# A change to a kernel

A Trainium2 kernel in raw Bass. Each change is traced through the code before it is run; then its result is given, and at the end why.

## The inputs

From the reference program:

~~~python
kernel_name = 'mk_xattn_ffn_d2_seqx_r8_c8e7ea'
~~~

The reference program's inputs, by name, type and shape:

~~~text
x: float32 [8, 128, 256]
ctx_2048: float32 [8, 128, 256]
L0_xattn_ssm_kernel: float32 [16, 256]
L0_xattn_D: float32 [16]
L0_ffn_Wr: float32 [256, 8]
L0_ffn_Wg: float32 [8, 256, 256]
L0_ffn_Wu: float32 [8, 256, 256]
L0_ffn_Wd: float32 [8, 256, 256]
L1_xattn_theta_w: float32 [64, 128]
L1_xattn_theta_b: float32 [64]
L1_xattn_phi_w: float32 [64, 128]
L1_xattn_phi_b: float32 [64]
L1_xattn_g_w: float32 [64, 128]
L1_xattn_g_b: float32 [64]
L1_xattn_ln_gamma: float32 [64, 256]
L1_xattn_ln_beta: float32 [64, 256]
L1_xattn_out_w: float32 [128, 64]
L1_xattn_out_b: float32 [128]
L1_ffn_gate_w: float32 [32, 256]
L1_ffn_w11: float32 [32, 128, 256]
L1_ffn_w33: float32 [32, 128, 256]
L1_ffn_w22: float32 [32, 256, 128]
L1_ffn_sw1: float32 [256, 256]
L1_ffn_sw2: float32 [256, 256]
L1_ffn_sw3: float32 [256, 256]
~~~

## The kernel

This version passes the check below. Parts that the changes do not touch are left out, as marked.

~~~python
from contextlib import ExitStack
import concourse.bass as bass
from concourse import mybir
P = 128
B, S, D = 8, 128, 256
TOK = B * S
KB = D // P
HALF = TOK // 2
HEADS, HD = 16, 8
PAIRS = HD * HD
KPAD = P - 1 + D + 1
UP_W = 2 * D
LAT = 64
# ... lines 14 to 18 left out
EPS = 1e-5
CHUNK, TILES = 256, 2
# ... lines 21 to 30 left out
def build(nc, x_d, ctx_d, ctxr_d, filt_d, skip_d, wr_d, up0_d, down0_d, theta_d, theta_b_d, phi_d, phi_b_d, g_d, g_b_d,
# ... lines 32 to 39 left out
    with ExitStack() as stack:
        def sb(name, shape, dt=f32):
            return stack.enter_context(nc.sbuf_tensor(name, shape, dt))
        def sem(name):
            return stack.enter_context(nc.semaphore(name))
        x_sb = sb("x_sb", [P, B, D])
        h_sb = sb("h_sb", [P, B, D])
        ctx_sb = sb("ctx_sb", [P, B, D])
        ident = sb("ident", [P, P])
        filt_row = sb("filt_row", [HEADS, KPAD])
        skip_col = sb("skip_col", [HEADS, 1])
# ... lines 51 to 59 stand in the diff
        gate_sb = sb("gate_sb", [P, KB, E1])
# ... lines 61 to 92 left out
        before = sb("before", [P, P])
# ... lines 94 to 105 left out
        y_in = [h_sb[:], yT[:].rearrange("p k (b c) -> p (k b c)", b=B).rearrange("p (b d) -> p b d", b=B)]
# ... lines 107 to 112 left out
        gamma_sb = sb("gamma_sb", [LAT, D])
        beta_sb = sb("beta_sb", [LAT, D])
        outw_sb = sb("outw_sb", [LAT, P])
        outb_sb = sb("outb_sb", [P, 1])
        nmax = sb("nmax", [P, B, KB])
        psum_row = sb("psum_row", [P, B, KB])
        prec = sb("prec", [P, B, KB])
        tick = sb("tick", [1, 1])
        stats2 = sb("stats2", [LAT, B, 6])
        mv2 = sb("mv2", [LAT, B, 2])
        mean_all = sb("mean_all", [LAT, B])
# ... lines 124 to 134 stand in the diff
        ctxr_sb = scoped("ctxr_sb", [P, KB, B, P])
        toep = [scoped(f"toep{i}", [P, D]) for i in range(2)]
        kv = [scoped(f"kv{i}", [P, KB, B * PAIRS]) for i in range(2)]
# ... lines 138 to 144 stand in the diff
        probT = [scoped(f"probT{i}", [P, KB, D]) for i in range(2)]
        tx = scoped("tx", [LAT, B, D])
        scope.close()
        silu_g = [scoped(f"silu_g{i}", [P, HALF]) for i in range(2)]
        hid = [scoped(f"hid{i}", [P, HALF]) for i in range(2)]
        rowbuf = [scoped(f"rowbuf{i}", [P, TILES, ROW]) for i in range(4)]
        meta = [scoped(f"meta{i}", [P, TILES, 2]) for i in range(4)]
        place = [scoped(f"place{i}", [P, TILES], i32) for i in range(4)]
        xT_hi = [scoped(f"xT_hi{i}", [P, KB, TILES * P], f32r) for i in range(2)]
        xT_lo = [scoped(f"xT_lo{i}", [P, KB, TILES * P], f32r) for i in range(2)]
        y_sb = [scoped(f"y_sb{i}", [P, TILES, D]) for i in range(4)]
        bank = [stack.enter_context(nc.psum_tensor(f"bank{i}", [P, 512], f32)) for i in range(8)]
        x_in, filt_in, skip_in, ctx_in, par_in, rw_in = (sem(n) for n in (
            "x_in", "filt_in", "skip_in", "ctx_in", "par_in", "rw_in"))
        ctxr_in = sem("ctxr_in")
        filt_summed, filt_out = sem("filt_summed"), sem("filt_out")
# ... lines 161 to 167 stand in the diff
        hT_turned, hT_hi_made, hT_lo_made = sem("hT_turned"), sem("hT_hi_made"), sem("hT_lo_made")
        rw_hi_made, rw_split = sem("rw_hi_made"), sem("rw_split")
        lgT_done, lgT_copied, mask_made, ranked = sem("lgT_done"), sem("lgT_copied"), sem("mask_made"), sem("ranked")
        table_made, h_staged, slots_made, rows_sent = (sem(n) for n in (
            "table_made", "h_staged", "slots_made", "rows_sent"))
        rows_init, init_made, ids_made = sem("rows_init"), sem("init_made"), sem("ids_made")
        logits_done, act_gate_in, act_gate_out = sem("logits_done"), sem("act_gate_in"), sem("act_gate_out")
        y_in_done, y_in_used = [sem(f"y_in_done{i}") for i in range(2)], sem("y_in_used")
        s_up_in, s_w_hi, s_w_split, s_g_done, s_u_done, s_silu, s_hid, s_down, yT_copied, y_turned = (sem(n) for n in (
            "s_up_in", "s_w_hi", "s_w_split", "s_g_done", "s_u_done", "s_silu", "s_hid", "s_down", "yT_copied",
            "y_turned"))
        class Ffn:
            def __init__(self, n):
                self.up_in = [sem(f"up_in{n}_{i}") for i in range(4)]
                self.down_in = [sem(f"down_in{n}_{i}") for i in range(4)]
                self.rows_in = [sem(f"rows_in{n}_{i}") for i in range(4)]
                self.sent = [sem(f"sent{n}_{i}") for i in range(4)]
                (self.w_hi_made, self.w_split, self.xT_turned, self.x_hi_made, self.x_split, self.up_done,
                 self.silu_made, self.hid_made, self.down_done, self.y_made, self.ticked) = (
                    sem(f"{name}{n}") for name in (
                        "w_hi_made", "w_split", "xT_turned", "x_hi_made", "x_split", "up_done", "silu_made",
                        "hid_made", "down_done", "y_made", "ticked"))
        ffns = [Ffn(0), Ffn(1)]
        th_done, th_copied, ph_done, ph_copied, gx_done, gx_copied = (sem(n) for n in (
            "th_done", "th_copied", "ph_done", "ph_copied", "gx_done", "gx_copied"))
# ... lines 193 to 202 stand in the diff
        MAXT = [MAXC[n] * UPE[n] // 4 for n in range(2)]
# ... lines 204 to 211 left out
        def run_steps(eng, n, step, more):
# ... lines 213 to 216 left out
            with eng.Fori(peeled, more + (MINT[n] - 1)) as i:
# ... lines 218 to 223 left out
        def load_turns(eng, n):
# ... lines 225 to 230 stand in the diff
            sp.dma_start(filt_row[:], filt_d).then_inc(filt_in, 16)
# ... lines 232 to 244 left out
            def empty_rows(chunk, count):
                sp.dma_start(rows_v[:, bass.ds(chunk * TILES, count * TILES)],
                             empty[:].unsqueeze(1).to_broadcast([P, count * TILES, ROW])).then_inc(rows_init, 16)
# ... lines 248 to 255 left out
            for n in range(2):
# ... lines 257 to 263 left out
                turns, more = load_turns(sp, n)
# ... lines 265 to 268 left out
                rows = rows_s.rearrange("(c t p) w -> c p t w", t=TILES, p=P)
# ... lines 270 to 277 left out
                def load(dst, src, done):
                    sp.dma_start(dst[:], src).then_inc(done, 16)
# ... lines 280 to 310 left out
                for slot in range(4 // upe):
                    sp.wait_ge(f.sent[slot], 32 * turns)
# ... lines 313 to 318 left out
            for q in range(4):
                sp.wait_ge(x_added, X_END - 3 + q)
                sp.dma_start(out_d.rearrange("b s d -> s b d")[:, 2 * q:2 * q + 2], x_sb[:, 2 * q:2 * q + 2])\
# ... lines 322 to 324 left out
        def _(pool):
# ... lines 326 to 328 left out
                                    pattern=[[-1, P]], channel_multiplier=1).then_inc(ident_made, 1)
# ... lines 330 to 335 stand in the diff
                    rows = ctxr_sb[:, blk].rearrange("p b (h j) -> p b h j", j=HD)[:, :, bass.ds(h, 1), :]\
                        .rearrange("p b o j -> p b (o j)")
                    k = rows.unsqueeze(3).to_broadcast([P, B, HD, HD])
                    v = rows.unsqueeze(2).to_broadcast([P, B, HD, HD])
                    last = nc.gpsimd.tensor_tensor(
                        kv[slot][:, blk].rearrange("p (b i j) -> p b i j", i=HD, j=HD), k, v, ALU.mult)
# ... lines 342 to 344 left out
            with pool.Fori(1, HEADS // 2) as i:
                for slot in range(2):
                    pool.wait_ge(conv_done, 2 * i + slot - 1)
# ... lines 348 to 354 stand in the diff
                                    pattern=[[1, E1], [-1, E1]], channel_multiplier=0)
# ... lines 356 to 359 left out
            nc.gpsimd.memset(staged[:, :, :, D + 2:ROW], 0.0)
# ... lines 361 to 366 stand in the diff
                    for b in range(B):
# ... lines 368 to 372 left out
                turns, more = load_turns(pool, n)
                def send(i, r, ahead):
# ... lines 375 to 380 left out
                    nc.gpsimd.tensor_tensor(tick[:], ident[0:1, 0:1], ident[0:1, 0:1], ALU.mult).then_inc(f.ticked, 1)
# ... lines 382 to 388 left out
                        send(i, r, -1)
# ... lines 390 to 403 stand in the diff
            act.dma_start(wr_sb[:], wr_d.rearrange("(k p) e -> p k e", p=P)).then_inc(rw_in, 16)
            act.dma_start(gate_sb[:], gate_d.rearrange("(k p) e -> p k e", p=P)).then_inc(rw_in, 16)
            for dst, src in ((theta_sb[:], theta_d), (phi_sb[:], phi_d), (gw_sb[:], g_d), (theta_b[:], theta_b_d),
                             (phi_b[:], phi_b_d), (g_b[:], g_b_d.partition_broadcast(P)),
# ... lines 408 to 417 stand in the diff
            for c in range(4):
                act.wait_ge(q_turned, c + 1)
                for blk in range(KB):
                    src = bank[c][:].rearrange("p (b k h i) -> p k b h i", b=2, k=KB, i=HD)[:, blk]
                    dst = qT[:, blk].rearrange("p h (b i) -> p b h i", i=HD)[:, 2 * c:2 * c + 2]
                    last = nc.scalar.activation(dst, src, ACT.Copy)
# ... lines 424 to 430 stand in the diff
                    nc.scalar.activation(hT_hi[:, k, half * HALF:(half + 1) * HALF], bank[c][:], ACT.Copy)\
# ... lines 432 to 436 left out
                if n == 0:
                    act.wait_ge(act_gate_in, 1)
                    nc.scalar.activation(ex[:], ex[:], ACT.Exp).then_inc(act_gate_out, 1)
# ... lines 440 to 442 left out
                for b in range(B):
                    nc.scalar.activation(staged[:, b, 0:TOPK[n], 0:D],
                                         h_sb[:, b].unsqueeze(1).to_broadcast([P, TOPK[n], D]), ACT.Copy)\
# ... lines 446 to 458 left out
                turns, more = load_turns(act, n)
# ... lines 460 to 469 left out
                def take_y(i, r, ahead):
# ... lines 471 to 474 left out
                    for t in range(TILES):
                        last = nc.scalar.activation(y_sb[slot][:, t], bank[4 + slot % 2][:, t * D:(t + 1) * D],
                                                    ACT.Copy, scale=meta[slot][:, t, 0:1])
# ... lines 478 to 490 left out
                take_y(turns, 0, -1)
# ... lines 492 to 494 left out
                for c in range(4):
# ... lines 496 to 502 stand in the diff
                                         ACT.Identity, bias=phi_b[:]).then_inc(ph_copied, 1)
                def exps(b):
                    act.wait_ge(max_made, b + 1)
# ... lines 506 to 513 stand in the diff
                    if b >= 2:
                        act.wait_ge(tx_done, b - 1)
                    nc.scalar.activation(probT[b % 2][:].rearrange("p k t -> p (k t)"), bank[6 + b % 2][:], ACT.Copy)\
                        .then_inc(pT_copied, 1)
# ... lines 518 to 523 stand in the diff
                        exps(b + 1)
                    copy_pT(b)
# ... lines 526 to 541 stand in the diff
            def link(ins):
# ... lines 543 to 554 stand in the diff
                link(last)
                for b in range(B):
# ... lines 557 to 567 stand in the diff
                    dst = x_sb[:, 2 * c:2 * c + 2].rearrange("p b d -> p (b d)")
                    ins = nc.vector.tensor_tensor(dst, dst, bank[first_bank + c][:], ALU.add)
                    ins.then_inc(x_added, 1)
            dve.wait_ge(filt_in, 32)
            nc.vector.tensor_tensor(filt_row[:, P - 1:P], filt_row[:, P - 1:P], skip_col[:], ALU.add)\
                .then_inc(filt_summed, 1)
            dve.wait_ge(x_in, 16)
            layer_norm(0)
            nc.vector.memset(logit[:, :, E0:2 * E0], LOWEST)
            for i in range(2):
                nc.vector.memset(rank[i][:, :, 0:16], 0.0)
                nc.vector.memset(cum[i][:, 0:4, :], 0.0)
            nc.vector.memset(gmax[:, :, GROUPS:2 * GROUPS], PAD)
            nc.vector.memset(allowed[:, :, E1:E1 + 8], PAD).then_inc(dve_consts, 1)
            for n, w in enumerate((wr_sb, gate_sb)):
                dve.wait_ge(rw_hi_made, n + 1)
                e = EXPERTS[n]
                nc.vector.tensor_tensor(rw[n][:, :, e:2 * e], w[:], rw[n][:, :, 0:e].bitcast(f32), ALU.subtract)\
                    .then_inc(rw_split, 1)
            dve.wait_ge(q_copied, 4)
            def head(h, slot):
                dve.wait_ge(conv_done, h + 1)
                q = qT[:, :, bass.ds(h, 1), :].rearrange("p k o n -> p k (o n)").unsqueeze(3)\
                    .to_broadcast([P, KB, B * HD, HD])
                for blk in range(KB):
                    ins = nc.vector.tensor_tensor(
                        prod[slot][:, blk].rearrange("p (n j) -> p n j", j=HD),
                        bank[4 + 2 * slot + blk][:].rearrange("p (n j) -> p n j", j=HD), q[:, blk], ALU.mult)
# ... lines 596 to 599 left out
                nc.vector.tensor_reduce(o, prod[slot][:].rearrange("p k (b i j) -> p (k b) j i", i=HD, j=HD),
                                        AX.X, ALU.add).then_inc(head_done, 1)
            with dve.Fori(0, HEADS // 2) as i:
                for slot in range(2):
                    head(2 * i + slot, slot)
            add_banks(o_turned, 1, 0)
            for n in range(2):
                f, upe = ffns[n], UPE[n]
                dve.wait_ge(x_added, (X_ATT0, X_ATT1)[n])
                layer_norm(1 if n == 0 else 3)
                for c in range(4):
                    dve.wait_ge(hT_hi_made, 4 * n + c + 1)
                    half, k = c // 2, c % 2
                    cols = slice(half * HALF, (half + 1) * HALF)
                    nc.vector.tensor_tensor(hT_lo[:, k, cols], bank[c][:], hT_hi[:, k, cols].bitcast(f32),
                                            ALU.subtract).then_inc(hT_lo_made, 1)
                g = gates[n]
                if n == 0:
# ... lines 618 to 620 left out
                    link(nc.vector.tensor_tensor(logit[:, :, 0:E0], logit[:, :, 0:E0], lg[:, :, 1], ALU.add))
# ... lines 622 to 624 left out
                    nc.vector.tensor_tensor(ex[:], logit[:, :, 0:E0], top8[:, :, 0:1].to_broadcast([P, B, E0]),
                                            ALU.subtract).then_inc(act_gate_in, 1)
# ... lines 627 to 635 left out
                    link(nc.vector.scalar_tensor_tensor(out=g[:], in0=marked[:, :, 0:E0], scalar=-LOWEST, in1=ex[:],
                                                        op0=ALU.is_equal, op1=ALU.mult))
                    link(nc.vector.tensor_reduce(gsum[:], g[:], AX.X, ALU.add))
                    link(nc.vector.reciprocal(grec[:], gsum[:]))
                    link(nc.vector.tensor_tensor(g[:], g[:], grec[:].unsqueeze(2).to_broadcast([P, B, E0]), ALU.mult))
                else:
# ... lines 642 to 644 left out
                    nc.vector.tensor_tensor(score[:, :, 0:E1], score[:, :, 0:E1], lg[:, :, 1], ALU.add)\
# ... lines 646 to 660 left out
                    for bh in range(2):
                        bs = slice(4 * bh, 4 * bh + 4)
# ... lines 663 to 666 left out
                    for bh in range(2):
                        bs = slice(4 * bh, 4 * bh + 4)
# ... lines 669 to 699 left out
                dve.wait_ge(consts_made, 1)
# ... lines 701 to 722 left out
                for k in range(TOPK[n]):
                    for values, buf in ((sf, pick[0]), (g[:], pick[1])):
# ... lines 725 to 730 left out
                        else:
                            nc.vector.tensor_reduce(staged[:, :, k, D], pk, AX.X, ALU.add).then_inc(slots_made, 1)
# ... lines 733 to 760 left out
                turns, more = load_turns(dve, n)
                def low_parts(i, r, ahead):
                    c, first_unit, _, cslot, _ = chunk_of(n, i, r, ahead)
                    if first_unit:
# ... lines 765 to 769 left out
                        nc.vector.tensor_tensor(xT_lo[par][:].rearrange("p k c -> p (k c)"), bank[2 + par][:],
                                                xT_hi[par][:].rearrange("p k c -> p (k c)").bitcast(f32),
                                                ALU.subtract).then_inc(f.x_split, 1)
                    slot, _ = step_slot(i, r, ahead)
                    dve.wait_ge(f.w_hi_made, 4 * i + r + ahead + 1)
                    nc.vector.tensor_tensor(w_lo[slot % 2][:], up_raw[slot][:], w_hi[slot % 2][:].bitcast(f32),
                                            ALU.subtract).then_inc(f.w_split, 1)
                low_parts(0, 0, 0)
                low_parts(0, 1, 0)
                def step(i, r, first, last):
# ... lines 780 to 788 left out
                    if n == 0:
                        ins = nc.vector.scalar_tensor_tensor(out=out, in0=sg, scalar=SWIGLU_LIMIT, in1=up_v,
                                                             op0=ALU.min, op1=ALU.mult)
                    else:
                        ins = nc.vector.tensor_tensor(out, sg, up_v, ALU.mult)
                    ins.then_inc(f.hid_made, 1)
# ... lines 795 to 798 left out
                for k in range(TOPK[n]):
# ... lines 800 to 802 left out
                    if k < TOPK[n] - 1:
                        ins = nc.vector.tensor_tensor(x_sb[:], x_sb[:], y_in[k % 2], ALU.add)
                        ins.then_inc(y_in_used, 1)
                    else:
                        for c in range(4):
                            part = x_sb[:, 2 * c:2 * c + 2]
                            nc.vector.tensor_tensor(part, part, y_in[k % 2][:, 2 * c:2 * c + 2], ALU.add)\
                                .then_inc(x_added, 1)
# ... lines 811 to 817 stand in the diff
                    dve.wait_ge(gx_done, c + 1)
                    nc.vector.tensor_tensor(gx[:, 4 * c:4 * c + 4].rearrange("p b k l -> p (b k) l"),
                                            bank[c][:].rearrange("p (n l) -> p n l", l=LAT),
                                            g_b[:].unsqueeze(1).to_broadcast([P, 4 * KB, LAT]), ALU.add)\
# ... lines 822 to 828 stand in the diff
                    link(nc.vector.reciprocal(prec[:, b, :], psum_row[:, b, :]))
                    for t in range(KB):
                        last = nc.vector.tensor_scalar(prob[b % 2][:, t], prob[b % 2][:, t], prec[:, b, t:t + 1],
                                                       None, ALU.mult)
                    last.then_inc(prob_made, 1)
# ... lines 834 to 879 stand in the diff
                                               ident[:])
# ... lines 881 to 910 left out
            for n in range(2):
                f, ne, upe = ffns[n], EXPERTS[n], UPE[n]
                pe.wait_ge(x_added, (X_ATT0, X_ATT1)[n])
                for c in range(4):
# ... lines 915 to 921 stand in the diff
                pe.wait_ge(rw_split, n + 1)
                for half in range(2):
                    pe.wait_ge(hT_lo_made, 4 * n + 2 * half + 2)
                    cols = slice(half * HALF, (half + 1) * HALF)
# ... lines 926 to 936 left out
                def shared_up(q):
# ... lines 938 to 941 left out
                    cols = slice(half * HALF, (half + 1) * HALF)
                    for m, done in enumerate((s_g_done, s_u_done)):
                        for k in range(KB):
                            wc = slice((m * KB + k) * P, (m * KB + k + 1) * P)
                            last = three_passes(bank[4 + m][:], (w_hi[u][:, wc], w_lo[u][:, wc]),
                                                (hT_hi[:, k, cols], hT_lo[:, k, cols]), k == 0, k == KB - 1)
                        last.then_inc(done, 1)
# ... lines 949 to 956 left out
                pe.wait_ge(consts_made, 1)
# ... lines 958 to 961 left out
                if n == 1:
# ... lines 963 to 975 left out
                    pe.wait_ge(x_added, X_ATT1 + 4)
                turns, more = load_turns(pe, n)
# ... lines 978 to 988 left out
                def up(i, r, first):
# ... lines 990 to 993 left out
                    if not (first and r < 2):
                        pe.wait_ge(f.hid_made, s - 1)
                    par = cslot % 2
                    for m in range(2):
                        for k in range(KB):
                            wc = slice((m * KB + k) * P, (m * KB + k + 1) * P)
# ... lines 1000 to 1003 left out
                def down(i, r, ahead):
# ... lines 1005 to 1007 left out
                    pe.wait_ge(f.hid_made, s + 1)
# ... lines 1009 to 1030 left out
                down(turns, 0, -1)
                if n == 1:
# ... lines 1033 to 1045 stand in the diff
                pe.wait_ge(th_copied, 4)
                for b in range(B):
                    for k in range(KB):
                        col = ((b % 4) * KB + k) * LAT
                        last = nc.tensor.matmul(bank[b // 4][:, col:col + LAT], h_sb[:, b, k * P:(k + 1) * P],
                                                gw_sb[:], start=True, stop=True)
                    if b % 4 == 3:
# ... lines 1053 to 1063 stand in the diff
                    if b >= 2:
                        pe.wait_ge(pT_copied, b - 1)
                    for k in range(KB):
                        for t in range(KB):
                            col = k * D + t * P
                            last = nc.tensor.transpose(bank[6 + b % 2][:, col:col + P],
                                                       prob[b % 2][:, t, k * P:(k + 1) * P], ident[:])
# ... lines 1071 to 1102 stand in the diff
           L1_ffn_w33, L1_ffn_w22, L1_ffn_sw1, L1_ffn_sw2, L1_ffn_sw3):
# ... lines 1104 to 1145 left out
~~~

## The check

Each version is built for the chip and then run in the instruction-level simulator with its race detector on. The run must end, and the outputs must be finite and agree with the reference within bounds. A version can fail by a data race, a semaphore race, a deadlock, NaN or inf, wrong values, a read of memory that it has not written, or a refusal by the build. The simulator fills memory that was never written with NaN and refuses most reads of bytes that still belong to an earlier tile. The race detector takes semaphore waits and drains, with what follows from them, as order. Queue order serves between TensorE's matmuls and transposes, except in the row-tile case below; on another engine it does not order a compute instruction's write after an earlier compute instruction's read, whatever the distance. It also counts as data races, when nothing orders them, two engines on one PSUM bank and 32-partition quadrant, reads included; two matmuls from different row tiles of one tiling mode into one bank and quadrant; and two Pool instructions in which different Q7 cores both read or both write the same 16 partitions, the cores being counted from each operand's start partition. A wait on an engine's compute instruction covers its earlier compute instructions. Most reads of SBUF or PSUM bytes last written under another tensor's name are refused, padding included.

## Change 1, to the kernel above

~~~diff
--- before.py
+++ after.py
@@ -51,9 +51,9 @@
         stats = sb("stats", [P, B, 6])
         mv = sb("mv", [P, B, 2])
         veps = sb("veps", [P, B])
-        std = sb("std", [P, B])
         rstd = sb("rstd", [P, B])
-        nwt = sb("nwt", [P, B])
+        shift = sb("shift", [P, B])
+        minus_half = sb("minus_half", [P, 1])
         hT_hi = sb("hT_hi", [P, KB, TOK], f32r)
         hT_lo = sb("hT_lo", [P, KB, TOK], f32r)
         wr_sb = sb("wr_sb", [P, KB, E0])
@@ -124,11 +124,10 @@
         dev = sb("dev", [LAT, B])
         spread = sb("spread", [LAT, B])
         veps2 = sb("veps2", [LAT, B])
-        std2 = sb("std2", [LAT, B])
         rstd2 = sb("rstd2", [LAT, B])
-        nwt2 = sb("nwt2", [LAT, B])
         shift2 = sb("shift2", [LAT, B])
         avg = sb("avg", [LAT, LAT])
+        thT = sb("thT", [LAT, B, D])
         scope = stack.enter_context(ExitStack())
         def scoped(name, shape, dt=f32):
             return scope.enter_context(nc.sbuf_tensor(name, shape, dt))
@@ -138,7 +137,6 @@
         qT = scoped("qT", [P, KB, HEADS, B * HD])
         prod = [scoped(f"prod{i}", [P, KB, B * PAIRS]) for i in range(2)]
         scope.close()
-        thT = scoped("thT", [LAT, B, D])
         phT = scoped("phT", [LAT, B, D])
         gx = scoped("gx", [P, B, KB, LAT])
         prob = [scoped(f"prob{i}", [P, KB, D]) for i in range(2)]
@@ -161,7 +159,8 @@
         toep_in = [sem(f"toep_in{i}") for i in range(2)]
         ident_made, consts_made, dve_consts = sem("ident_made"), sem("consts_made"), sem("dve_consts")
         dve_step = sem("dve_step")
-        var_ready, std_ready, normed = sem("var_ready"), sem("std_ready"), sem("normed")
+        var_ready, rstd_ready, shift_ready = sem("var_ready"), sem("rstd_ready"), sem("shift_ready")
+        normed = [sem("normed_v"), sem("normed_a")]
         q_turned, q_copied = sem("q_turned"), sem("q_copied")
         kv_made, conv_done, prod_made, head_done = sem("kv_made"), sem("conv_done"), sem("prod_made"), sem("head_done")
         o_turned, x_added = sem("o_turned"), sem("x_added")
@@ -193,10 +192,10 @@
         sc_done, max_made, exp_made, prob_made, pT_turned, pT_copied, tx_done, tx_copied, tx_stats = (sem(n) for n in (
             "sc_done", "max_made", "exp_made", "prob_made", "pT_turned", "pT_copied", "tx_done", "tx_copied",
             "tx_stats"))
-        mean_in, mean_done, dev_in, dev_done, var2_ready, std2_ready, shift_made = (sem(n) for n in (
-            "mean_in", "mean_done", "dev_in", "dev_done", "var2_ready", "std2_ready", "shift_made"))
-        z_made, zg_made, zb_made, relu_made, w_done, ctx_added = (sem(n) for n in (
-            "z_made", "zg_made", "zb_made", "relu_made", "w_done", "ctx_added"))
+        mean_in, mean_done, dev_in, dev_done, var2_ready, rstd2_ready, shift_made = (sem(n) for n in (
+            "mean_in", "mean_done", "dev_in", "dev_done", "var2_ready", "rstd2_ready", "shift_made"))
+        z_made, zb_made, relu_made, w_done, ctx_added = (sem(n) for n in (
+            "z_made", "zb_made", "relu_made", "w_done", "ctx_added"))
         out_done = sem("out_done")
         block = stack.enter_context(nc.Block())
         up_d, down_d, y_s = [up0_d, up1_d], [down0_d, down1_d], [y0_s, y1_s]
@@ -225,6 +224,12 @@
             eng.wait_ge(table_made, n + 1)
             more = eng.value_load(more_i[n][0:1, 0:1], min_val=0, max_val=MAXT[n] - MINT[n])
             return more + MINT[n], more
+        def wait_normed(eng, k, batches):
+            eng.wait_ge(normed[0], 4 * k + min(batches, 4))
+            if batches > 4:
+                eng.wait_ge(normed[1], 4 * k + batches - 4)
+        SCORES = (4, 5, 0)
+        OUT = (2, 3, 4, 5)
         X_ATT0, X_FFN0, X_ATT1, X_END = 4, 8, 12, 20
         @block.sync
         def _(sp):
@@ -330,6 +335,13 @@
             nc.gpsimd.memset(empty[:], 0.0).then_inc(ids_made, 1)
             pool.wait_ge(ids_made, 1)
             nc.gpsimd.memset(empty[:, D + 1:D + 2].bitcast(i32), NOWHERE).then_inc(init_made, 1)
+            nc.gpsimd.memset(minus_half[:], -0.5).then_inc(ids_made, 1)
+            def power(k):
+                pool.wait_ge(var_ready, k + 1)
+                nc.gpsimd.tensor_tensor(rstd[:], veps[:], minus_half[:].to_broadcast([P, B]), ALU.pow)\
+                    .then_inc(rstd_ready, 1)
+            pool.wait_ge(ids_made, 2)
+            power(0)
             pool.wait_ge(ctxr_in, 32)
             def products(h, slot):
                 for blk in range(KB):
@@ -348,7 +360,7 @@
                     products(2 * i + slot, slot)
             nc.gpsimd.memset(ones[:], 1.0).then_inc(ids_made, 1)
             nc.gpsimd.memset(upto[:], 1.0).then_inc(ids_made, 1)
-            pool.wait_ge(ids_made, 3)
+            pool.wait_ge(ids_made, 4)
             nc.gpsimd.affine_select(out=before[:], in_=ones[:], compare_op=ALU.is_gt, fill=0.0, base=0,
                                     pattern=[[1, P]], channel_multiplier=-1)
             nc.gpsimd.affine_select(out=upto[:], in_=upto[:], compare_op=ALU.is_ge, fill=0.0, base=0,
@@ -361,6 +373,7 @@
             nc.gpsimd.memset(avg[:], 1.0 / LAT).then_inc(consts_made, 1)
             for n in range(2):
                 f = ffns[n]
+                power(1 if n == 0 else 3)
                 pool.wait_ge(rows_init, 16 * (HEADS // 2 + n * MAXC[1] // 8))
                 for k in range(TOPK[n]):
                     pool.wait_ge(slots_made, n * TOPK[0] + k + 1)
@@ -390,14 +403,15 @@
                 run_steps(pool, n, step, more)
                 send(turns, 0, -1)
                 if n == 0:
-                    pool.wait_ge(normed, 3 * B)
+                    power(2)
+                    wait_normed(pool, 2, B)
                     pool.wait_ge(ctx_in, 16)
                     nc.gpsimd.tensor_tensor(x_sb[:], x_sb[:], ctx_sb[:], ALU.add).then_inc(ctx_added, 1)
-                    for c in range(4):
-                        pool.wait_ge(zg_made, c + 1)
-                        chunk = tx[:, 2 * c:2 * c + 2]
-                        nc.gpsimd.tensor_tensor(chunk, chunk, beta_sb[:].unsqueeze(1).to_broadcast([LAT, 2, D]),
-                                                ALU.add).then_inc(zb_made, 1)
+                    for g in range(2):
+                        pool.wait_ge(var2_ready, g + 1)
+                        bs = slice(4 * g, 4 * g + 4)
+                        nc.gpsimd.tensor_tensor(rstd2[:, bs], veps2[:, bs], minus_half[0:LAT].to_broadcast([LAT, 4]),
+                                                ALU.pow).then_inc(rstd2_ready, 1)
         @block.scalar
         def _(act):
             act.dma_start(x_sb[:], x_d.rearrange("b s d -> s b d")).then_inc(x_in, 16)
@@ -408,10 +422,12 @@
                              (gamma_sb[:], gamma_d), (beta_sb[:], beta_d), (outw_sb[:], outw_d),
                              (outb_sb[:], outb_d)):
                 act.dma_start(dst, src).then_inc(par_in, 16)
-            def sqrt_of_var(k):
-                act.wait_ge(var_ready, k + 1)
-                nc.scalar.activation(std[:], veps[:], ACT.Sqrt).then_inc(std_ready, 1)
-            sqrt_of_var(0)
+            def normalise_half(k):
+                act.wait_ge(shift_ready, k + 1)
+                for b in range(B // 2, B):
+                    nc.scalar.activation(h_sb[:, b], x_sb[:, b], ACT.Identity, bias=shift[:, b:b + 1],
+                                         scale=rstd[:, b:b + 1]).then_inc(normed[1], 1)
+            normalise_half(0)
             act.wait_ge(rw_in, 32)
             for n, w in enumerate((wr_sb, gate_sb)):
                 nc.scalar.activation(rw[n][:, :, 0:EXPERTS[n]], w[:], ACT.Copy).then_inc(rw_hi_made, 1)
@@ -424,7 +440,7 @@
                 last.then_inc(q_copied, 1)
             for n in range(2):
                 f, ne = ffns[n], EXPERTS[n]
-                sqrt_of_var(1 if n == 0 else 3)
+                normalise_half(1 if n == 0 else 3)
                 for c in range(4):
                     act.wait_ge(hT_turned, 4 * n + c + 1)
                     half, k = c // 2, c % 2
@@ -496,7 +512,7 @@
                     act.wait_ge(th_done, c + 1)
                     nc.scalar.activation(thT[:, 2 * c:2 * c + 2].rearrange("p b t -> p (b t)"), bank[c][0:LAT, :],
                                          ACT.Identity, bias=theta_b[:]).then_inc(th_copied, 1)
-                sqrt_of_var(2)
+                normalise_half(2)
                 for c in range(4):
                     act.wait_ge(ph_done, c + 1)
                     nc.scalar.activation(phT[:, 2 * c:2 * c + 2].rearrange("p b t -> p (b t)"), bank[4 + c][0:LAT, :],
@@ -506,8 +522,9 @@
                     if b >= 2:
                         act.wait_ge(pT_turned, b - 1)
                     for t in range(KB):
-                        last = nc.scalar.activation(prob[b % 2][:, t], bank[4 + b % 2][:, t * D:(t + 1) * D], ACT.Exp,
-                                                    bias=nmax[:, b, t:t + 1], accum_out=psum_row[:, b, t:t + 1])
+                        last = nc.scalar.activation(prob[b % 2][:, t], bank[SCORES[b % 3]][:, t * D:(t + 1) * D],
+                                                    ACT.Exp, bias=nmax[:, b, t:t + 1],
+                                                    accum_out=psum_row[:, b, t:t + 1])
                     last.then_inc(exp_made, 1)
                 def copy_pT(b):
                     act.wait_ge(pT_turned, b + 1)
@@ -518,6 +535,16 @@
                 def copy_tx(b):
                     act.wait_ge(tx_done, b + 1)
                     nc.scalar.activation(tx[:, b], bank[2 + b % 2][0:LAT, 0:D], ACT.Copy).then_inc(tx_copied, 1)
+                def spread_out(g):
+                    act.wait_ge(shift_made, g + 1)
+                    for b in range(4 * g, 4 * g + 4):
+                        nc.scalar.activation(tx[:, b], tx[:, b], ACT.Identity, scale=rstd2[:, b:b + 1],
+                                             bias=shift2[:, b:b + 1]).then_inc(z_made, 1)
+                def rectify(g):
+                    for c in (2 * g, 2 * g + 1):
+                        act.wait_ge(zb_made, c + 1)
+                        nc.scalar.activation(tx[:, 2 * c:2 * c + 2], tx[:, 2 * c:2 * c + 2], ACT.Relu)\
+                            .then_inc(relu_made, 1)
                 exps(0)
                 for b in range(B):
                     if b + 1 < B:
@@ -526,16 +553,10 @@
                     if b >= 1:
                         copy_tx(b - 1)
                 copy_tx(B - 1)
-                act.wait_ge(var2_ready, 1)
-                nc.scalar.activation(std2[:], veps2[:], ACT.Sqrt).then_inc(std2_ready, 1)
-                act.wait_ge(shift_made, 1)
-                for b in range(B):
-                    nc.scalar.activation(tx[:, b], tx[:, b], ACT.Identity, scale=rstd2[:, b:b + 1],
-                                         bias=shift2[:, b:b + 1]).then_inc(z_made, 1)
-                for c in range(4):
-                    act.wait_ge(zb_made, c + 1)
-                    nc.scalar.activation(tx[:, 2 * c:2 * c + 2], tx[:, 2 * c:2 * c + 2], ACT.Relu)\
-                        .then_inc(relu_made, 1)
+                spread_out(0)
+                rectify(0)
+                spread_out(1)
+                rectify(1)
         @block.vector
         def _(dve):
             count = [0]
@@ -543,12 +564,6 @@
                 count[0] += 1
                 ins.then_inc(dve_step, 1)
                 dve.wait_ge(dve_step, count[0])
-            def newton(r, s, v, t):
-                link(nc.vector.reciprocal(r, s))
-                link(nc.vector.tensor_tensor(t, r, r, ALU.mult))
-                link(nc.vector.tensor_tensor(t, t, v, ALU.mult))
-                link(nc.vector.tensor_scalar(t, t, -0.5, 1.5, ALU.mult, ALU.add))
-                link(nc.vector.tensor_tensor(r, r, t, ALU.mult))
             def layer_norm(k):
                 for b in range(B):
                     last = nc.vector.bn_stats(stats[:, b, :], x_sb[:, b, :])
@@ -557,11 +572,12 @@
                     last = nc.vector.bn_aggr(mv[:, b, :], stats[:, b, :])
                 link(last)
                 nc.vector.tensor_scalar(veps[:], mv[:, :, 1], EPS, None, ALU.add).then_inc(var_ready, 1)
-                dve.wait_ge(std_ready, k + 1)
-                newton(rstd[:], std[:], veps[:], nwt[:])
-                for b in range(B):
+                dve.wait_ge(rstd_ready, k + 1)
+                nc.vector.scalar_tensor_tensor(out=shift[:], in0=mv[:, :, 0], scalar=-1.0, in1=rstd[:],
+                                               op0=ALU.mult, op1=ALU.mult).then_inc(shift_ready, 1)
+                for b in range(B // 2):
                     nc.vector.tensor_scalar(h_sb[:, b, :], x_sb[:, b, :], mv[:, b, 0:1], rstd[:, b:b + 1],
-                                            ALU.subtract, ALU.mult).then_inc(normed, 1)
+                                            ALU.subtract, ALU.mult).then_inc(normed[0], 1)
             def add_banks(turned, wait, first_bank):
                 for c in range(4):
                     dve.wait_ge(turned, wait + c)
@@ -811,7 +827,6 @@
                         dve.sem_inc(y_in_used, 1)
                 if n == 1:
                     continue
-                dve.wait_ge(x_added, X_FFN0)
                 layer_norm(2)
                 dve.wait_ge(par_in, 160)
                 for c in range(2):
@@ -822,7 +837,7 @@
                         .then_inc(gx_copied, 1)
                 def row_max(b):
                     dve.wait_ge(sc_done, b + 1)
-                    nc.vector.tensor_reduce(nmax[:, b, :], bank[4 + b % 2][:].rearrange("p (k t) -> p k t", k=KB),
+                    nc.vector.tensor_reduce(nmax[:, b, :], bank[SCORES[b % 3]][:].rearrange("p (k t) -> p k t", k=KB),
                                             AX.X, ALU.max, negate=True).then_inc(max_made, 1)
                 def normalise(b):
                     dve.wait_ge(exp_made, b + 1)
@@ -834,46 +849,74 @@
                 def tx_statistics(b):
                     dve.wait_ge(tx_copied, b + 1)
                     nc.vector.bn_stats(stats2[:, b, :], tx[:, b, :]).then_inc(tx_stats, 1)
+                def mean_rows(g):
+                    dve.wait_ge(tx_stats, 4 * g + 4)
+                    for b in range(4 * g, 4 * g + 4):
+                        last = nc.vector.bn_aggr(mv2[:, b, :], stats2[:, b, :])
+                    last.then_inc(mean_in, 1)
+                def spread_rows(g):
+                    bs = slice(4 * g, 4 * g + 4)
+                    dve.wait_ge(mean_done, g + 1)
+                    link(nc.vector.tensor_copy(mean_all[:, bs], bank[1][0:LAT, 16 * g:16 * g + 4]))
+                    link(nc.vector.tensor_tensor(dev[:, bs], mv2[:, bs, 0], mean_all[:, bs], ALU.subtract))
+                    link(nc.vector.tensor_tensor(dev[:, bs], dev[:, bs], dev[:, bs], ALU.mult))
+                    nc.vector.tensor_tensor(spread[:, bs], dev[:, bs], mv2[:, bs, 1], ALU.add).then_inc(dev_in, 1)
+                def variance(g):
+                    bs = slice(4 * g, 4 * g + 4)
+                    dve.wait_ge(dev_done, g + 1)
+                    nc.vector.tensor_scalar(veps2[:, bs], bank[1][0:LAT, 16 * g + 8:16 * g + 12], EPS, None, ALU.add)\
+                        .then_inc(var2_ready, 1)
+                def shifts(g):
+                    bs = slice(4 * g, 4 * g + 4)
+                    dve.wait_ge(rstd2_ready, g + 1)
+                    nc.vector.scalar_tensor_tensor(out=shift2[:, bs], in0=mean_all[:, bs], scalar=-1.0,
+                                                   in1=rstd2[:, bs], op0=ALU.mult, op1=ALU.mult)\
+                        .then_inc(shift_made, 1)
+                def affine(g):
+                    for c in (2 * g, 2 * g + 1):
+                        dve.wait_ge(z_made, 2 * c + 2)
+                        chunk = tx[:, 2 * c:2 * c + 2]
+                        link(nc.vector.tensor_tensor(chunk, chunk, gamma_sb[:].unsqueeze(1).to_broadcast([LAT, 2, D]),
+                                                     ALU.mult))
+                        nc.vector.tensor_tensor(chunk, chunk, beta_sb[:].unsqueeze(1).to_broadcast([LAT, 2, D]),
+                                                ALU.add).then_inc(zb_made, 1)
+                def add_out(g):
+                    dve.wait_ge(ctx_added, 1)
+                    for c in (2 * g, 2 * g + 1):
+                        dve.wait_ge(w_done, c + 1)
+                        dst = x_sb[:, 2 * c:2 * c + 2].rearrange("p b d -> p (b d)")
+                        nc.vector.scalar_tensor_tensor(out=dst, in0=bank[OUT[c]][:], scalar=outb_sb[:], in1=dst,
+                                                       op0=ALU.add, op1=ALU.add).then_inc(x_added, 1)
                 row_max(0)
+                row_max(1)
                 for b in range(B):
-                    if b + 1 < B:
-                        row_max(b + 1)
+                    if b + 2 < B:
+                        row_max(b + 2)
                     normalise(b)
                     if b >= 2:
                         tx_statistics(b - 2)
+                    if b == 5:
+                        mean_rows(0)
+                    if b == 6:
+                        spread_rows(0)
+                    if b == 7:
+                        variance(0)
+                        shifts(0)
                 tx_statistics(B - 2)
                 tx_statistics(B - 1)
-                dve.wait_ge(tx_stats, B)
-                for b in range(B):
-                    last = nc.vector.bn_aggr(mv2[:, b, :], stats2[:, b, :])
-                last.then_inc(mean_in, 1)
-                dve.wait_ge(mean_done, 1)
-                link(nc.vector.tensor_copy(mean_all[:], bank[0][0:LAT, 0:B]))
-                link(nc.vector.tensor_tensor(dev[:], mv2[:, :, 0], mean_all[:], ALU.subtract))
-                link(nc.vector.tensor_tensor(dev[:], dev[:], dev[:], ALU.mult))
-                nc.vector.tensor_tensor(spread[:], dev[:], mv2[:, :, 1], ALU.add).then_inc(dev_in, 1)
-                dve.wait_ge(dev_done, 1)
-                nc.vector.tensor_scalar(veps2[:], bank[1][0:LAT, 0:B], EPS, None, ALU.add).then_inc(var2_ready, 1)
-                dve.wait_ge(std2_ready, 1)
-                newton(rstd2[:], std2[:], veps2[:], nwt2[:])
-                nc.vector.scalar_tensor_tensor(out=shift2[:], in0=mean_all[:], scalar=-1.0, in1=rstd2[:],
-                                               op0=ALU.mult, op1=ALU.mult).then_inc(shift_made, 1)
-                for c in range(4):
-                    dve.wait_ge(z_made, 2 * c + 2)
-                    chunk = tx[:, 2 * c:2 * c + 2]
-                    nc.vector.tensor_tensor(chunk, chunk, gamma_sb[:].unsqueeze(1).to_broadcast([LAT, 2, D]),
-                                            ALU.mult).then_inc(zg_made, 1)
-                dve.wait_ge(ctx_added, 1)
-                for c in range(4):
-                    dve.wait_ge(w_done, c + 1)
-                    dst = x_sb[:, 2 * c:2 * c + 2].rearrange("p b d -> p (b d)")
-                    nc.vector.scalar_tensor_tensor(out=dst, in0=bank[4 + c][:], scalar=outb_sb[:], in1=dst,
-                                                   op0=ALU.add, op1=ALU.add).then_inc(x_added, 1)
+                mean_rows(1)
+                spread_rows(1)
+                variance(1)
+                affine(0)
+                shifts(1)
+                affine(1)
+                add_out(0)
+                add_out(1)
         @block.tensor
         def _(pe):
             pe.wait_ge(ident_made, 2)
             for b in range(B):
-                pe.wait_ge(normed, b + 1)
+                wait_normed(pe, 0, b + 1)
                 for blk in range(KB):
                     col = (b % 2) * D + blk * P
                     last = nc.tensor.transpose(bank[b // 2][:, col:col + P], h_sb[:, b, blk * P:(blk + 1) * P],
@@ -915,7 +958,7 @@
                     half, k = c // 2, c % 2
                     for m in range(4):
                         b = 4 * half + m
-                        pe.wait_ge(normed, (8 if n == 0 else 24) + b + 1)
+                        wait_normed(pe, 1 if n == 0 else 3, b + 1)
                         last = nc.tensor.transpose(bank[c][:, m * P:(m + 1) * P], h_sb[:, b, k * P:(k + 1) * P],
                                                    ident[:])
                     last.then_inc(hT_turned, 1)
@@ -1033,13 +1076,15 @@
                     continue
                 pe.wait_ge(par_in, 160)
                 pe.wait_ge(ctx_in, 16)
-                pe.wait_ge(x_added, X_FFN0)
+                pe.wait_ge(f.hid_made, 4 * turns)
                 for c in range(4):
                     nc.tensor.matmul(bank[c][0:LAT, :], theta_sb[:],
                                      ctx_sb[:, 2 * c:2 * c + 2].rearrange("p b t -> p (b t)"), start=True, stop=True)\
                         .then_inc(th_done, 1)
                 for c in range(4):
-                    pe.wait_ge(normed, 16 + 2 * c + 2)
+                    if c == 0:
+                        pe.wait_ge(x_added, X_FFN0)
+                    wait_normed(pe, 2, 2 * c + 2)
                     nc.tensor.matmul(bank[4 + c][0:LAT, :], phi_sb[:],
                                      h_sb[:, 2 * c:2 * c + 2].rearrange("p b t -> p (b t)"), start=True, stop=True)\
                         .then_inc(ph_done, 1)
@@ -1053,11 +1098,11 @@
                         last.then_inc(gx_done, 1)
                 pe.wait_ge(ph_copied, 4)
                 def scores(b):
-                    if b >= 2:
-                        pe.wait_ge(exp_made, b - 1)
+                    if b >= 3:
+                        pe.wait_ge(exp_made, b - 2)
                     for t in range(KB):
-                        last = nc.tensor.matmul(bank[4 + b % 2][:, t * D:(t + 1) * D], thT[:, b, t * P:(t + 1) * P],
-                                                phT[:, b, :], start=True, stop=True)
+                        last = nc.tensor.matmul(bank[SCORES[b % 3]][:, t * D:(t + 1) * D],
+                                                thT[:, b, t * P:(t + 1) * P], phT[:, b, :], start=True, stop=True)
                     last.then_inc(sc_done, 1)
                 def turn_probs(b):
                     pe.wait_ge(prob_made, b + 1)
@@ -1071,32 +1116,47 @@
                     last.then_inc(pT_turned, 1)
                 def weigh(b):
                     pe.wait_ge(pT_copied, b + 1)
-                    if b == 0:
-                        pe.wait_ge(gx_copied, 2)
                     if b >= 2:
                         pe.wait_ge(tx_copied, b - 1)
                     for k in range(KB):
                         last = nc.tensor.matmul(bank[2 + b % 2][0:LAT, 0:D], gx[:, b, k, :], probT[b % 2][:, k, :],
                                                 start=(k == 0), stop=(k == KB - 1))
                     last.then_inc(tx_done, 1)
+                def average(done, column, rows):
+                    nc.tensor.matmul(bank[1][0:LAT, column:column + 4], avg[:], rows, start=True, stop=True)\
+                        .then_inc(done, 1)
+                def means(g):
+                    pe.wait_ge(mean_in, g + 1)
+                    average(mean_done, 16 * g, mv2[:, 4 * g:4 * g + 4, 0])
+                def spreads(g):
+                    pe.wait_ge(dev_in, g + 1)
+                    average(dev_done, 16 * g + 8, spread[:, 4 * g:4 * g + 4])
+                def outputs(g):
+                    for c in (2 * g, 2 * g + 1):
+                        pe.wait_ge(relu_made, c + 1)
+                        nc.tensor.matmul(bank[OUT[c]][:], outw_sb[:],
+                                         tx[:, 2 * c:2 * c + 2].rearrange("p b t -> p (b t)"),
+                                         start=True, stop=True).then_inc(w_done, 1)
                 scores(0)
+                scores(1)
+                pe.wait_ge(gx_copied, 2)
+                pe.wait_ge(consts_made, 1)
                 for b in range(B):
-                    if b + 1 < B:
-                        scores(b + 1)
+                    if b + 2 < B:
+                        scores(b + 2)
                     turn_probs(b)
                     if b >= 1:
                         weigh(b - 1)
+                    if b == 5:
+                        means(0)
+                    if b == 6:
+                        spreads(0)
                 weigh(B - 1)
-                pe.wait_ge(consts_made, 1)
-                pe.wait_ge(mean_in, 1)
-                nc.tensor.matmul(bank[0][0:LAT, 0:B], avg[:], mv2[:, :, 0], start=True, stop=True)\
-                    .then_inc(mean_done, 1)
-                pe.wait_ge(dev_in, 1)
-                nc.tensor.matmul(bank[1][0:LAT, 0:B], avg[:], spread[:], start=True, stop=True).then_inc(dev_done, 1)
-                for c in range(4):
-                    pe.wait_ge(relu_made, c + 1)
-                    nc.tensor.matmul(bank[4 + c][:], outw_sb[:], tx[:, 2 * c:2 * c + 2].rearrange("p b t -> p (b t)"),
-                                     start=True, stop=True).then_inc(w_done, 1)
+                means(1)
+                pe.wait_ge(tx_copied, B)
+                spreads(1)
+                outputs(0)
+                outputs(1)
 def kernel(x, ctx_2048, L0_xattn_ssm_kernel, L0_xattn_D, L0_ffn_Wr, L0_ffn_Wg, L0_ffn_Wu, L0_ffn_Wd,
            L1_xattn_theta_w, L1_xattn_theta_b, L1_xattn_phi_w, L1_xattn_phi_b, L1_xattn_g_w, L1_xattn_g_b,
            L1_xattn_ln_gamma, L1_xattn_ln_beta, L1_xattn_out_w, L1_xattn_out_b, L1_ffn_gate_w, L1_ffn_w11,
~~~

### Trace

1. Hunks in order.
- Buffers: `std`, `nwt`, `std2`, `nwt2` go. `shift`, `minus_half` come in. `thT` moves from the scoped region to a permanent tensor.
- Semaphores: `normed` becomes a pair; `rstd_ready`, `shift_ready`, `rstd2_ready` are new; `zg_made` goes.
- Helpers: `wait_normed`, `SCORES = (4, 5, 0)`, `OUT = (2, 3, 4, 5)`.
- Pool: `power(k)`, `ids_made` count 3 to 4, the group-wise `rstd2`; the beta add leaves.
- Scalar: `normalise_half` (batches 4-7), exps on three banks, `spread_out`, `rectify`.
- Vector: Newton removed, `shift`, batches 0-3 only; `dve.wait_ge(x_added, X_FFN0)` removed before `layer_norm(2)`; three-bank scores; two-group output norm on bank 1.
- Tensor: `wait_normed`; theta matmuls wait on `hid_made`; scores run two ahead; `means`, `spreads`, `outputs`.

2. Space. `thT` is 8*256*4 = 8192 bytes per partition. The second scope falls from about 36 KiB to 28 KiB, but the first scope (8+2+8+8+8 = 34 KiB) now sets the height, so the stack grows by roughly 6 to 8 KiB. The full total cannot be formed from the printed lines. Since `thT` is now permanent, its early write touches no `rowbuf` or `hid` bytes.

3. Normalise counts. Each call gives 4 increments on `normed[0]` and 4 on `normed[1]`. For k=0, b=0 the wait is `normed[0]` >= 1; for b=4 it is 4 and `normed[1]` >= 1. For k=2, c=3: 12 and 12. For k=3, b=7: 16 and 16. Calls run 0, 1, 2, 3 on Vector, Scalar and Pool alike. Counts agree.

4. Is `rstd` overwritten while Scalar still reads it? `power(1)` waits `var_ready` 2. Vector reached that through `o_turned`, and the Tensor engine had waited `normed[1]` 4 before its first turn phase ended. `shift` is protected by the same chain. `veps` is rewritten only after `rstd_ready` was waited. These close.

5. Pool operands. `ALU.pow` on `veps[:]` and `minus_half` is SBUF only, fp32; the Trainium skill does not say whether pow is offered there. `minus_half` is written with `ids_made` 2 and waited for. `ones` and `upto` then give 4, matching the new wait. Lines 356 to 359 are left out.

6. `layer_norm(2)` on the Vector engine. Before it, for the last k:
`nc.vector.tensor_tensor(part, part, y_in[k % 2][:, 2 * c:2 * c + 2], ALU.add).then_inc(x_added, 1)` writes x_sb batches 0-1, 2-3, 4-5, 6-7. Next come `dve.sem_inc(y_in_used, 1)`, `if n == 1: continue`, and now directly `layer_norm(2)`. Its first instruction is `last = nc.vector.bn_stats(stats[:, b, :], x_sb[:, b, :])`. Does anything order these reads after the writes? The removed line was the only wait on `x_added` between them. Inside `layer_norm`, the first `link(last)` comes after all eight `bn_stats`. The waits inside the k loop precede the last adds. Batch 0 is read four instructions after its add, and batch 6 seven after.

7. Can queue order serve? The Trainium skill's VectorE page says the DRAIN after each Vector instruction does not make a same-engine read-after-write safe, and a semaphore is what gives the order. The check takes waits and drains as order and exempts only TensorE. The rest of the kernel orders each Vector read-after-write by a wait. The other layer norms keep theirs: `x_in` for 0, `x_added` 4 and 12 for 1 and 3. `sem_inc` carries no printed drain; if it were lowered to one, it would order the pair. The Trainium skill's PSUM page says a sequencer-side increment is not completion. This stands as an unordered write and read of x_sb.

8. Could that pair be ordered indirectly, by the Tensor engine's `pe.wait_ge(x_added, X_FFN0)`? That sits before the phi matmul and feeds back to Vector first through `gx_done`, after the statistics were taken. It does not help.

9. Theta matmuls on banks 0-3. `pe.wait_ge(f.hid_made, 4 * turns)` is the count of the last step, which `down` has already waited for. Vector's hid and low-part reads precede it, and Scalar's silu and x_hi reads feed them. The up bank numbers lie in left-out lines.

10. Score ring. Scores 0 and 1 go to banks 4 and 5 after `ph_copied` 4. Score 2 goes to bank 0 after `gx_copied` 2. Score 3 returns to bank 4 after `exp_made` 1, which also follows `row_max(0)`. Score 7 uses bank 5 after `exp_made` 5. Clean.

11. Bank 1, group 0: the mean at columns 0-3 waits `mean_in` 1; Vector copies it before `dev_in` 1; the spread goes to 8-11. `variance(0)` at b=7 reads those, and `means(1)` waits `mean_in` 2, issued after it. Group 1 repeats at 16 and 24. No shared-bank overlap.

12. Deadlock? Vector at b=5 needs `tx_copied` 4, from `weigh(3)` at b=4. At b=6 `mean_done` 1 comes from the Tensor engine's b=5, and `dev_in` 1 comes after `normalise(6)`, which `turn_probs(6)` needs. At b=7 `rstd2_ready` 1 needs only Pool, past `power(2)`. Tail: `affine(0)` needs `z_made` 4 from `spread_out(0)`; `rectify(0)` needs `zb_made` 2; `spread_out(1)` needs `shift_made` 2, made after `affine(0)`. It progresses.

13. `outputs`: banks 2 and 3 follow `tx_copied` 8; banks 4 and 5 follow the last exps. `add_out` waits `ctx_added` and `w_done`. `tx` in-place writes follow the statistics through `shift_made`. Closed.

14. Weighing: waits, banks and counts elsewhere hold on the printed lines. The one open place is x_sb between the last FFN add and `bn_stats` of `layer_norm(2)`, on one engine, with its wait removed. It is certain on every schedule unless `sem_inc` counts as a drain. The forecast is a data race on x_sb.

Verdict before the run: it fails with a data race (chance of passing: 24 in 100).

### Result

The version failed with a data race.

~~~text
RaceCondition: Single-core race (core 0)
READ(x_sb) without proper synchronization with prior op WRITE(x_sb) which is DVE instruction #259, but this READ is only synchronized with DVE instructions through #258.
Prior Instruction I-2621 : DVE TensorTensor wait:S[y_in_used]>=1 out=[dt.float32@x_sb_set:[[2048, 128], [1, 512]]] in=[dt.float32@x_sb_set:[[2048, 128], [1, 512]], dt.float32@yT_set:[[2048, 128], [1, 512]]] op=AluOpType.add  update:S[x_added]++1
Current Instruction I-2626 : DVE BNStats out=[dt.float32@stats_set:[[48, 128], [1, 6]]] in=[dt.float32@x_sb_set:[[2048, 128], [1, 256]]] 
~~~

## Trying a fix

Steps 6 and 7 found this fault. I-2621, DVE instruction #259, is a final-k add into x_sb that raises x_added; I-2626 is a BNStats of `layer_norm(2)` reading x_sb, synchronized only through #258. The deleted `dve.wait_ge(x_added, X_FFN0)` must return directly before that call, covering all four adds.

~~~diff
--- before.py
+++ after.py
@@ -828,4 +828,5 @@
                 if n == 1:
                     continue
+                dve.wait_ge(x_added, X_FFN0)
                 layer_norm(2)
                 dve.wait_ge(par_in, 160)
~~~

The four final adds of the first FFN bring x_added from 4 to 8, and they precede the restored wait on Vector, so it covers every x_sb write and cannot block itself. The other layer norms already wait on their inputs. No count or byte changes. The left-out bank numbers and Pool waits, the Pool `pow`, and the new bank 1 schedule have not been tested beyond this point, so a hidden second fault is the remaining risk. Chance of passing: 84 in 100.

The patched version passed the check.

The run confirms that the restored wait closes the fault and that no second one was behind it in this check; the patched version was not run on a chip. It is a real cure, but by one wait for all four chunks: batch 0 needs only count 5. Waits for counts 5, 6, 7 and 8 inside `layer_norm(2)`, before batches 0, 2, 4 and 6, would order the same pairs, so the try's "must return directly before that call" is stricter than the rule. The other printed `layer_norm` calls already stand behind a wait.

## Why change 1 failed

The rule, from the check: a VectorE read of bytes written earlier on VectorE needs order from a wait or drain, directly or through what follows from one. Before the change the deleted line gave it.

On the chip, not run: the Trainium skill's VectorE page reports that one intervening DVE op removed the staleness. Here every conflicting pair has at least three compute instructions between, so that measurement gives no sign of stale data here. It was made on other ops and is no guarantee, and the same page says that the vendor's compiler treats such a read as needing a semaphore.

The trace in hindsight. The forecast was right. Step 6 decided it, and step 7 supplied the rule. Step 6's "four instructions after" counts compute instructions; with the `sem_inc` the ids differ by five, if the pair is chunk 0 and batch 0, as is likely. Step 7 left out the same page's remark on one intervening DVE op, so it says less about the chip than it suggests. Step 2's first scope "sets the height" was not shown: the FFN scope depends on `ROW`, which is left out. Step 9 rested on left-out bank lines. The result settles that `sem_inc` gave no order here. The patched version builds and keeps Pool `ALU.pow`, which closes step 5's doubt for the check only.

To carry over. When a change deletes a same-engine VectorE wait before a reader, find what else orders each earlier write with the reads of its bytes; a helper's later link and a bare `sem_inc` did not order them in this check.
